# A change to a kernel

A Trainium2 kernel in raw Bass. Each change is traced through the code before it is run; then its result is given, and at the end why.

## The inputs

From the reference program:

~~~python
kernel_name = 'mk_vit_tower_cls_d1_tok_img768_r4_e5889c'
~~~

The reference program's inputs, by name, type and shape:

~~~text
x: float32 [32, 3, 128, 128]
cls_tok: float32 [1, 1, 192]
L0_tok_W_proj: float32 [192, 768]
L0_tok_b_proj: float32 [192]
L0_attn_W_Q: float32 [12, 192, 64]
L0_attn_b_Q: float32 [12, 64]
L0_attn_W_K: float32 [12, 192, 64]
L0_attn_b_K: float32 [12, 64]
L0_attn_W_V: float32 [12, 192, 64]
L0_attn_b_V: float32 [12, 64]
L0_attn_W_O: float32 [12, 64, 192]
L0_attn_b_O: float32 [192]
L0_ffn_gate_weight: float32 [8, 192]
L0_ffn_gate_bias: float32 [8]
L0_ffn_w1: float32 [8, 128, 192]
L0_ffn_w2: float32 [8, 192, 128]
L0_ffn_w3: float32 [8, 128, 192]
L0_ffn_sw1: float32 [128, 192]
L0_ffn_sw2: float32 [192, 128]
L0_ffn_sw3: float32 [128, 192]
~~~

## The kernel

This version passes the check below. Parts that the changes do not touch are left out, as marked.

~~~python
from contextlib import ExitStack
import concourse.bass as bass
from concourse import mybir
F32 = mybir.dt.float32
F32R = mybir.dt.float32r
ALU = mybir.AluOpType
ACT = mybir.ActivationFunctionType
AX_X = mybir.AxisListType.X
P = 128
HUGE = 3.0e38
IGNORE = -100000.0
LN_EPS = 1e-05
SUM_EPS = 1e-06
class Signal:
    def __init__(self, sem, per_group, before=0):
        self.sem, self.per_group, self.before = sem, per_group, before
    def at(self, g, n):
        return g * self.per_group + (self.before + n)
def vit_tower(nc, xt, w_proj, w_qkv, w_o, w_gate, w_ffn, w_2, b_heads, b_tokens, cls_rows, out):
    NG, _, KC, TG = xt.shape
    D = w_proj.shape[2]
    DR = D - P
    HP = w_o.shape[1]
    DH = 64
    HD = HP * P
    NE = w_2.shape[1]
    NR = NE - 1
    NQ = DH
    NK = NQ + 1
    IMG = TG // NQ
    NT = TG // P
    SC = 2 * NK
    NH2 = HP // 2
    VR = 64
    CB = HP
    NGRP = 4
    assert D == P + DR and DR == 64 and TG == 512 and NQ == 64
    with ExitStack() as ctx:
        def sb(name, shape, dt=F32):
            return ctx.enter_context(nc.sbuf_tensor(name, shape, dt))
        def over(base, first, name, shape, dt=F32):
            return nc.alloc_sbuf_tensor_at(name, shape, dt, offset=base + 4 * first)
        def sem(name):
            return ctx.enter_context(nc.semaphore(name))
        bank = [ctx.enter_context(nc.psum_tensor(f"bank{i}", [P, 512], F32)) for i in range(8)]
        ident = sb("ident", [P, P])
# ... lines 47 to 53 stand in the diff
        NW = w_qkv.shape[2]
        qkv_a = sb("qkv_a", [P, 2, NW], F32R)
        qkv_d = sb("qkv_d", [P, 2, NW], F32R)
        NF = w_ffn.shape[2]
        ffn_a = sb("ffn_a", [P, 2, NF], F32R)
        ffn_d = sb("ffn_d", [P, 2, NF], F32R)
        gate_a = sb("gate_a", [P, 2, NR], F32R)
        gate_d = sb("gate_d", [P, 2, NR], F32R)
        gate_raw = sb("gate_raw", [P, 2, NR])
        btok = sb("btok", [P, D + NR])
        bproj, gbias = btok[:, 0:D], btok[:, D:D + NR]
        bheads = sb("bheads", [P, 3, HP])
        bq, bk, bv = (bheads[:, n, :] for n in range(3))
        crows = sb("crows", [1, 2, D])
        c_row, bo = crows[:, 0, :], crows[:, 1, :]
# ... lines 69 to 75 stand in the diff
        h1 = sb("h1", [P, NT, D])
        xn = sb("xn", [P, NT, D])
        xa_hi = sb("xa_hi", [P, TG], F32R)
        xa_lo = sb("xa_lo", [P, TG], F32R)
        xd = sb("xd", [P, TG], F32R)
        n_q, n_v, n_pt, n_s = HP * TG, NT * HD, 2 * HP * P, 2 * 2 * HP * NK
# ... lines 82 to 87 stand in the diff
        smax = sb("smax", [P, 2, 2 * HP])
        rsum = sb("rsum", [P, 2, 2 * HP])
# ... lines 90 to 96 stand in the diff
        hid_lo = over(place_base, NE * TG, "hid_lo", [P, NE, TG], F32R)
        stats1 = sb("stats1", [P, NT, 6])
        mv1 = sb("mv1", [P, NT, 2])
        stats2 = sb("stats2", [P, NT, 6])
        mv2 = sb("mv2", [P, NT, 2])
        g_lg = sb("g_lg", [P, NT, 2 * NR])
        g_sc = sb("g_sc", [P, NT, NR])
        g_s = sb("g_s", [P, NT, NR])
# ... lines 105 to 118 left out
        vblk = silu[:].rearrange("p a t -> p (a t)")[:, 0:HP * VR].rearrange("p (j c) -> p j c", j=HP)
# ... lines 120 to 126 left out
        stage = over(place_base, n_q, "stage", [P, 3, 2, WT])
        assert 6 * WT <= n_v + n_pt
        d_cls, d_small, d_wo, d_w2, d_gate = (sem(n) for n in (
            "d_cls", "d_small", "d_wo", "d_w2", "d_gate"))
        d_first = [sem(f"d_first{i}") for i in range(KC // 2)]
        d_raw = [sem(f"d_raw{i}") for i in range(3)]
        x_loaded = sem("x_loaded")
        stored = sem("stored")
        consts = sem("consts")
        waited = sem("waited")
        pool_step = sem("pool_step")
        w_hi, w_lo = sem("w_hi"), sem("w_lo")
        f_hi, f_lo = sem("f_hi"), sem("f_lo")
        c_pe, c_act, c_dve, c_pool = sem("c_pe"), sem("c_act"), sem("c_dve"), sem("c_pool")
        tok_done = Signal(sem("tok_done"), NT)
        h0_done = Signal(sem("h0_done"), NT)
        ln1 = Signal(sem("ln1"), 2 * NT + 1)
        rstd1 = Signal(sem("rstd1"), 1)
        xn1 = Signal(sem("xn1"), NT)
        x1_turned = Signal(sem("x1_turned"), 2)
        x1_hi = Signal(sem("x1_hi"), 2)
        x1_lo = Signal(sem("x1_lo"), 2)
# ... lines 149 to 151 left out
        s_done = Signal(sem("s_done"), 2 * NT)
        s_masked = Signal(sem("s_masked"), 2 * NT)
        s_max = Signal(sem("s_max"), NT)
        s_shifted = Signal(sem("s_shifted"), NT)
        s_exp = Signal(sem("s_exp"), NT)
        s_sum = Signal(sem("s_sum"), 2 * NT)
        p_done = Signal(sem("p_done"), NT)
        p_turned = Signal(sem("p_turned"), 2 * NT)
# ... lines 160 to 167 stand in the diff
        x2_turned = Signal(sem("x2_turned"), 2)
        x2_hi = Signal(sem("x2_hi"), 2)
        x2_lo = Signal(sem("x2_lo"), 2)
        gate_done = Signal(sem("gate_done"), 1)
        NGS = 23
        gate_step = Signal(sem("gate_step"), NGS)
        g_exp = Signal(sem("g_exp"), 1)
        cw_turned = Signal(sem("cw_turned"), 1)
# ... lines 176 to 188 left out
        y_stored = Signal(stored, 32, before=32)
        A_, D_ = slice(0, P), slice(P, D)
        RW = 384
# ... lines 192 to 203 left out
        def qkv_third(i):
            n = (i + 1) % 3
            return slice(n * WT, (n + 1) * WT)
        def wait_apart(eng, semaphore, value):
            eng.wait_ge(semaphore, value)
            eng.sem_inc(waited, 1)
# ... lines 210 to 218 left out
        def _(sp):
            def third(i, w, c):
                sp.dma_start(stage[:, i, :, :], w[:, :, c]).then_inc(d_raw[i], 16)
            def first(i):
                c = slice(2 * i, 2 * i + 2)
                sp.dma_start(wproj[:, c, :], w_proj[:, c, :]).then_inc(d_first[i], 16)
                sp.dma_start(xg[:, c, :], xt[0][:, c, :]).then_inc(d_first[i], 16)
            sp.dma_start(crows[:], cls_rows).then_inc(d_cls, 16)
            first(0)
            third(0, w_qkv, qkv_third(0))
            third(1, w_qkv, qkv_third(1))
            first(1)
            third(2, w_qkv, qkv_third(2))
# ... lines 232 to 238 stand in the diff
                third(i, w_ffn, slice(i * WT, (i + 1) * WT))
            sp.dma_start(gate_raw[:], w_gate).then_inc(d_gate, 16)
            sp.dma_start(w2_raw[:, :, 1, :], w_2).then_inc(d_w2, 16)
            sp.wait_ge(tok_done.sem, tok_done.at(0, NT))
            sp.dma_start(xg[:], xt[1]).then_inc(x_loaded, 16)
            def store_group(g, t0=0, t1=NT):
                sp.wait_ge(y_kept.sem, y_kept.at(g, 2 * t1))
                for i in range(2):
                    dst = out[bass.ds(g * IMG + 2 * t0, 2 * (t1 - t0)), 1:1 + NQ, :].rearrange(
                        "(t i) q n -> i q t n", i=2)[i]
                    sp.dma_start(dst, h1[i * NQ:(i + 1) * NQ, t0:t1, :]).then_inc(stored, 16)
            with sp.Fori(0, NG - 2) as g:
                sp.wait_ge(tok_done.sem, tok_done.at(g + 1, NT))
                sp.dma_start(xg[:], xt[bass.ds(g + 2, 1)].rearrange("a p c t -> (a p) c t")
# ... lines 253 to 255 left out
            sp.wait_ge(c_dve, 18)
            sp.dma_start(out[:, 0, :].rearrange("(a b) n -> a b n", a=1),
# ... lines 258 to 260 left out
            sp.wait_ge(stored, 32 + NG * 32 + 32 + 16)
        @block.gpsimd
        def _(pool):
            steps = [0]
            def step(ins):
                ins.then_inc(pool_step, 1)
                steps[0] += 1
                pool.wait_ge(pool_step, steps[0])
            nc.gpsimd.memset(ones[:], 1.0)
            nc.gpsimd.memset(power[:], -0.5)
            nc.gpsimd.memset(vblk, 0.0)
# ... lines 272 to 276 left out
            step(nc.gpsimd.memset(ident[:], 0.0))
            step(nc.gpsimd.affine_select(out=ident[:], in_=ident[:], compare_op=ALU.not_equal, fill=1.0,
                                         base=0, pattern=[[-1, P]], channel_multiplier=1))
            nc.gpsimd.memset(const_row[:, CB:CB + 1], 1.0)
            step(nc.gpsimd.memset(pcls[:, :, :, CB:CB + 1].rearrange("p a b c -> p (a b) c"), 1.0))
            for h in range(2):
                m = causal[h * NQ:(h + 1) * NQ, 0:NQ]
                step(nc.gpsimd.affine_select(out=m, in_=m, compare_op=ALU.is_ge, fill=IGNORE,
                                             base=0, pattern=[[-1, NQ]], channel_multiplier=1))
# ... lines 286 to 294 left out
            step(nc.gpsimd.memset(oh, 0.0))
            step(nc.gpsimd.affine_select(out=oh, in_=oh, compare_op=ALU.not_equal, fill=1.0, base=0,
                                         pattern=[[-1, NR], [0, P]], channel_multiplier=1))
            step(nc.gpsimd.affine_select(out=oh, in_=oh, compare_op=ALU.not_equal, fill=1.0, base=-32,
# ... lines 299 to 302 left out
            for i in range(3):
                c = slice(i * WT, (i + 1) * WT)
                for n, w in enumerate((ffn_a, ffn_d)):
                    pool.wait_ge(f_hi, 2 * i + n + 1)
                    nc.gpsimd.tensor_tensor(w[:, 1, c], stage[:, i, n, :], w[:, 0, c].bitcast(F32),
                                            ALU.subtract).then_inc(f_lo, 1)
            pool.wait_ge(d_gate, 16)
            for n, w in enumerate((gate_a, gate_d)):
# ... lines 311 to 316 stand in the diff
                                    ALU.subtract).then_inc(f_lo, 1)
            def hidden_low(g, c):
                pool.wait_ge(f_up.sem, f_up.at(g, c + 1))
                e = expert(c)
                nc.gpsimd.tensor_tensor(hid_lo[:, e, :], hid[:, e, :], hid_hi[:, e, :].bitcast(F32),
                                        ALU.subtract).then_inc(f_low.sem, 1)
            def group(g):
                for t in range(NT):
# ... lines 325 to 330 left out
                    nc.gpsimd.tensor_tensor(pn[:, b], pr[:, :, 0:NQ],
                                            r.unsqueeze(2).to_broadcast([P, 2 * HP, NQ]), ALU.mult)
                    nc.gpsimd.tensor_tensor(
                        pcls[:, b, :, 0:HP].rearrange("p i j -> p j i"),
                        pr[:, :, NQ].rearrange("p (j i) -> p j i", i=2),
                        r.rearrange("p (j i) -> p j i", i=2), ALU.mult).then_inc(p_done.sem, 1)
            def rstd2_of(g):
                pool.wait_ge(ln2.sem, ln2.at(g, 2 * NT + 1))
# ... lines 339 to 351 left out
            pool.wait_ge(c_act, 14)
# ... lines 353 to 362 left out
        def _(pe):
            def embed(g, tiles):
                if tiles[0] == 0:
                    pe.wait_ge(x_loaded, g * 16)
                for t in tiles:
                    for c in range(KC):
                        mm = pe.matmul(bank[4 + t][:, 0:D], xg[:, c, t * P:(t + 1) * P], wproj[:, c, :],
                                       start=(c == 0), stop=(c == KC - 1))
                    mm.then_inc(tok_done.sem, 1)
            def embed_first(i):
                pe.wait_ge(d_first[i], 32)
                for c in (2 * i, 2 * i + 1):
                    for t in range(NT):
                        mm = pe.matmul(bank[4 + t][:, 0:D], xg[:, c, t * P:(t + 1) * P], wproj[:, c, :],
                                       start=(c == 0), stop=(c == KC - 1))
                        if c == KC - 1:
                            mm.then_inc(tok_done.sem, 1)
# ... lines 380 to 392 left out
            def qkv(g, chunks):
                for n in chunks:
# ... lines 395 to 399 left out
                    if n < 2 * HP:
                        parts = split_products(xa_hi[:], xa_lo[:], xd[:], qkv_a, qkv_d,
                                               slice(n * P, (n + 1) * P))
                        for i, (x, w) in enumerate(parts):
                            if n == 0 and i in (0, 2, 3):
                                wait_tokens(g, (0, None, 1, 2)[i], x1_hi, x1_lo)
                            mm = pe.matmul(dst[:], w, x, start=(i == 0), stop=(i == 4))
                    else:
                        t, half = divmod(n - 2 * HP, 2)
                        tok = slice(t * P, (t + 1) * P)
                        c0 = 2 * HD + half * (HD // 2)
                        parts = split_products(xa_hi[:, tok], xa_lo[:, tok], xd[:, tok], qkv_a, qkv_d,
                                               slice(c0, c0 + HD // 2))
                        for i, (x, w) in enumerate(parts):
                            mm = pe.matmul(dst[:, 0:HD // 2], x, w, start=(i == 0), stop=(i == 4))
                    mm.then_inc(qkv_done.sem, 1)
            def scores(g, t):
                dst = (bank[2], bank[3])
                if t == 0:
                    wait_apart(pe, qkv_kept.sem, qkv_kept.at(g, 2 * HP))
                for j in range(HP):
                    if t >= 1 and j % NH2 == 0:
                        wait_apart(pe, s_masked.sem, s_masked.at(g, 2 * (t - 1) + j // NH2 + 1))
                    for i in range(2):
                        c0 = ((j % NH2) * 2 + i) * NK
                        for h in range(2):
                            hs = slice(h * DH, (h + 1) * DH)
                            mm = pe.matmul(dst[j // NH2][hs, c0:c0 + NK], q[hs, j, t, i * NQ:(i + 1) * NQ],
                                           k[hs, j, 2 * t + i, :], start=True, stop=True)
                    if j % NH2 == NH2 - 1:
                        mm.then_inc(s_done.sem, 1)
            def turn_p(g, t):
                pe.wait_ge(p_done.sem, p_done.at(g, t + 1))
                for half in range(2):
                    if t >= 1:
                        pe.wait_ge(p_kept.sem, p_kept.at(g, 2 * (t - 1) + half + 1))
                    for j in range(NH2):
                        jj = half * NH2 + j
                        mm = pe.transpose(bank[4 + half][:, j * P:(j + 1) * P],
                                          pn[:, t % 2, 2 * jj:2 * jj + 2, :].rearrange("p i k -> p (i k)"),
                                          ident[:])
                    if half == 0:
                        for h in range(2):
                            hs = slice(h * NQ, (h + 1) * NQ)
                            for i in range(2):
                                c0 = NH2 * P + i * NQ
                                mm = pe.matmul(bank[4][h * 32:(h + 1) * 32, c0:c0 + NQ],
                                               pcls[hs, t % 2, i, :], ident[hs, hs], start=True, stop=True)
                    mm.then_inc(p_turned.sem, 1)
# ... lines 449 to 455 stand in the diff
                    for h in range(2):
                        for i in range(2):
                            ks = slice(i * NQ, (i + 1) * NQ)
                            mm = pe.matmul(bank[6 + i][h * DH:(h + 1) * DH, j * NQ:(j + 1) * NQ],
                                           v[ks, t, (2 * j + h) * DH:(2 * j + h + 1) * DH],
                                           pt[ks, t % 2, j, h * NQ:(h + 1) * NQ], start=True, stop=True)
# ... lines 462 to 472 stand in the diff
                    dst = bank[2][:, t * 2 * NR:(t + 1) * 2 * NR]
                    for i, (x, w) in enumerate(((xa_hi, gate_a), (xa_lo, gate_a), (xd, gate_d))):
                        if t == 0:
                            wait_tokens(g, i, x2_hi, x2_lo)
                        mm = pe.matmul(dst, x[:, tok], w[:].rearrange("p a e -> p (a e)"),
                                       start=(i == 0), stop=(i == 2))
                mm.then_inc(gate_done.sem, 1)
            def hidden(g, c):
# ... lines 481 to 483 left out
                for n, done in ((0, f1_done), (1, f3_done)):
# ... lines 485 to 489 left out
                    parts = split_products(xa_hi[:], xa_lo[:], xd[:], ffn_a, ffn_d, slice(c0, c0 + P))
                    for i, (x, w) in enumerate(parts):
                        mm = pe.matmul(bank[4 + 2 * n + c % 2][:], w, x, start=(i == 0), stop=(i == 4))
                    mm.then_inc(done.sem, 1)
# ... lines 494 to 501 left out
            def experts(g):
                for c in range(NE):
                    hidden(g, c)
                    if c == EARLY - 1:
                        pe.wait_ge(gate_step.sem, gate_base(g, NGS))
                        for t in range(NT):
                            mm = pe.matmul(bank[3][0:40, t * P:(t + 1) * P], cw[:, t, :], ident[:],
                                           start=True, stop=True)
                        mm.then_inc(cw_turned.sem, 1)
# ... lines 511 to 516 left out
            def down(g):
                for t in range(NT):
                    for n in range(NE):
# ... lines 520 to 526 left out
                        tok = slice(t * P, (t + 1) * P)
                        pe.matmul(y_bank(t)[:, 0:2 * D], hid_hi[:, e, tok],
                                  w2[:, e].rearrange("p a n -> p (a n)"), start=(n == 0), stop=False)
                        mm = pe.matmul(y_bank(t)[:, 0:D], hid_lo[:, e, tok], w2[:, e, 0, :],
                                       start=False, stop=(n == NE - 1))
                    mm.then_inc(y_done.sem, 1)
# ... lines 533 to 536 left out
            def class_columns(n):
                pe.matmul(bank[n][:, 0:2], c_xn[:, 0:P], ones[0:1, :], start=True, stop=True)
                pe.matmul(bank[n][:, 2:4], c_xn[:, P:2 * P], ones[0:1, :], start=True, stop=True
                          ).then_inc(c_pe, 1)
            def class_row(dst, w_a, w_d, c0):
                parts = split_products(c_a_hi[:, 0:1], c_a_lo[:, 0:1], c_d[:, 0:1], w_a, w_d,
                                       slice(c0, c0 + RW))
                for i, (x, w) in enumerate(parts):
                    mm = pe.matmul(dst[0:1, 0:RW], x, w, start=(i == 0), stop=(i == 4))
                return mm
            def turn_rows(dst, row, count):
                for n in range(count):
                    mm = pe.matmul(dst[:, 2 * n:2 * n + 2], row(n), ones[0:1, :], start=True, stop=True)
                mm.then_inc(c_pe, 1)
            def class_gate():
                for i, (x, w) in enumerate(((c_a_hi, gate_a), (c_a_lo, gate_a), (c_d, gate_d))):
                    mm = pe.matmul(bank[0][0:1, 256:256 + 2 * NR], x[:, 0:1],
                                   w[:].rearrange("p a e -> p (a e)"), start=(i == 0), stop=(i == 2))
                mm.then_inc(c_pe, 1)
            def class_ffn(n):
                if n == 0:
                    pe.wait_ge(p_kept.sem, p_kept.at(NG - 1, 2 * NT))
                if n >= 4:
                    pe.wait_ge(c_act, 7 + n - 3)
                class_row(bank[4 + n % 4], ffn_a, ffn_d, n * RW).then_inc(c_pe, 1)
# ... lines 562 to 564 left out
            def class_output():
                pe.wait_ge(c_dve, 16)
                for e in range(NE):
                    pe.matmul(bank[2][0:1, 0:2 * D], c_hid[:, 0, e:e + 1],
                              w2[:, e].rearrange("p a n -> p (a n)"), start=(e == 0), stop=False)
                    mm = pe.matmul(bank[2][0:1, 0:D], c_hid[:, 1, e:e + 1], w2[:, e, 0, :],
                                   start=False, stop=(e == NE - 1))
                mm.then_inc(c_pe, 1)
# ... lines 573 to 575 left out
            pe.wait_ge(c_act, 2)
            pe.wait_ge(c_dve, 5)
            embed_first(0)
            for n in range(2):
                for i in range(2):
                    pe.wait_ge(w_hi, 2 * n + 2)
                    pe.wait_ge(w_lo, 2 * n + 2)
                    mm = class_row(bank[2 * n + i], qkv_a, qkv_d, HD + (2 * n + i) * RW)
                if n == 1:
                    mm.then_inc(c_pe, 1)
                embed_first(n + 1)
            pe.wait_ge(c_act, 3)
            turn_rows(bank[0], lambda n: c_kv[:, n * P:(n + 1) * P], 2 * HP)
            turn(0, xn1, x1_turned, bank[2], bank[4])
# ... lines 590 to 596 stand in the diff
            pe.wait_ge(w_lo, 6)
            def attention(g):
# ... lines 599 to 606 stand in the diff
                    qkv(g, range(4, 6))
                    pe.wait_ge(c_act, 6)
                    pe.wait_ge(c_dve, 13)
                    class_gate()
                    qkv(g, range(6, 2 * HP))
                    pe.wait_ge(gate_step.sem, gate_step.at(g, 1))
                else:
                    qkv(g, range(2 * HP))
# ... lines 615 to 623 left out
                values(g, 0)
                turn_p(g, 1)
                scores(g, 3)
                project(g, 0)
                values(g, 1)
                turn_p(g, 2)
                project(g, 1)
                values(g, 2)
                turn_p(g, 3)
                project(g, 2)
                values(g, 3)
                if last(g):
                    class_ffn(0)
                    class_ffn(1)
                else:
                    embed(g + 1, [0])
                project(g, 3)
            def values_of(t):
                return range(2 * HP + 2 * t, 2 * HP + 2 * t + 2)
            with pe.Fori(0, NG - 1) as g:
                attention(g)
# ... lines 645 to 651 stand in the diff
                turn(g + 1, xn1, x1_turned, bank[4], bank[5])
                down(g)
            g = NG - 1
            attention(g)
            for n in range(2, NF // RW):
                class_ffn(n)
            turn(g, xn2, x2_turned, bank[0], bank[1])
            gate(g)
# ... lines 660 to 663 left out
        def _(act):
            def split_hi(g, turned, hi, from_a, from_d):
                act.wait_ge(turned.sem, turned.at(g, 1))
                nc.scalar.copy(xa_hi[:], from_a[:]).then_inc(hi.sem, 1)
                act.wait_ge(turned.sem, turned.at(g, 2))
                nc.scalar.copy(xd[0:DR, :], from_d[0:DR, :]).then_inc(hi.sem, 1)
            def keep_qkv(g, chunks):
                for n in chunks:
# ... lines 672 to 676 left out
                    elif n < 2 * HP:
                        ins = nc.scalar.activation(k[:, n - HP, :, 0:NQ],
                                                   src[:].rearrange("p (m c) -> p m c", c=NQ), ACT.Identity,
                                                   bias=bk[:, n - HP:n - HP + 1])
                    else:
                        if n == 2 * HP:
                            act.wait_ge(f_lo, 8)
                        t, half = divmod(n - 2 * HP, 2)
                        ins = nc.scalar.copy(v[:, t, half * (HD // 2):(half + 1) * (HD // 2)],
                                             src[:, 0:HD // 2])
                    ins.then_inc(qkv_kept.sem, 1)
            def exp(g, t):
                act.wait_ge(s_shifted.sem, s_shifted.at(g, t + 1))
                nc.scalar.activation(s[:, t % 2, :], s[:, t % 2, :], ACT.Exp).then_inc(s_exp.sem, 1)
            def keep_p(g, t):
# ... lines 692 to 704 stand in the diff
                v0 = 2 * HP
                if last(g):
                    keep_qkv(g, range(4))
                    class_hi(1, 6)
                    keep_qkv(g, range(4, 9))
                    act.wait_ge(gate_step.sem, gate_step.at(g, 2))
                    nc.scalar.activation(g_sc[0:1, 0, :], g_sc[0:1, 0, :], ACT.Exp, scale=-1.0
                                         ).then_inc(c_act, 1)
# ... lines 713 to 730 left out
            def experts(g):
                act.wait_ge(gate_step.sem, gate_base(g, 2))
                nc.scalar.activation(g_sc[:], g_sc[:], ACT.Exp, scale=-1.0).then_inc(g_exp.sem, 1)
                if last(g):
                    nc.scalar.activation(c_raw[:, :, 0, :], c_raw[:, :, 0, :], ACT.Silu).then_inc(c_act, 1)
                for c in range(NE):
# ... lines 737 to 743 left out
                    if c == EARLY - 1:
                        act.wait_ge(cw_turned.sem, cw_turned.at(g, 1))
                        nc.scalar.copy(cwt[:], bank[3][0:40, :]).then_inc(cw_hi.sem, 1)
                for n in weighed_after(NE - 1):
                    hidden_up(g, n)
            def hidden_up(g, c):
# ... lines 750 to 753 left out
                nc.scalar.copy(hid_hi[:, expert(c), :], hid[:, expert(c), :]
# ... lines 755 to 759 left out
            def class_hi(b, c_pe_step):
                act.wait_ge(c_pe, c_pe_step)
                nc.scalar.copy(c_a_hi[:], bank[b][:, 0:2]).then_inc(c_act, 1)
                nc.scalar.copy(c_d[:], bank[b][:, 2:4]).then_inc(c_act, 1)
            def expert_weights_hi(i):
                act.wait_ge(d_raw[i], 32)
                c = slice(i * WT, (i + 1) * WT)
                for n, w in enumerate((ffn_a, ffn_d)):
                    nc.scalar.copy(w[:, 0, c], stage[:, i, n, :]).then_inc(f_hi, 1)
            class_hi(0, 1)
            for i in range(3):
                act.wait_ge(d_raw[i], 16)
                for n, w in enumerate((qkv_a, qkv_d)):
                    nc.scalar.copy(w[:, 0, qkv_third(i)], stage[:, i, n, :]).then_inc(w_hi, 1)
            act.wait_ge(c_pe, 2)
            for n in range(4):
                ins = nc.scalar.copy(c_kv[:, n * RW:(n + 1) * RW], bank[n][0:1, 0:RW])
            ins.then_inc(c_act, 1)
            expert_weights_hi(0)
# ... lines 779 to 785 stand in the diff
                attention(g)
                split_hi(g, x2_turned, x2_hi, bank[0], bank[1])
                experts(g)
                split_hi(g + 1, x1_turned, x1_hi, bank[4], bank[5])
            g = NG - 1
            attention(g)
            for n in range(NF // RW):
                act.wait_ge(c_pe, 8 + n)
                nc.scalar.copy(c_ffn[:, n * RW:(n + 1) * RW], bank[4 + n % 4][0:1, 0:RW]).then_inc(c_act, 1)
# ... lines 795 to 797 left out
        def _(dve):
            def split_lo(g, hi, lo, from_a, from_d):
                dve.wait_ge(hi.sem, hi.at(g, 1))
                nc.vector.tensor_tensor(xa_lo[:], from_a[:], xa_hi[:].bitcast(F32), ALU.subtract
                                        ).then_inc(lo.sem, 1)
                dve.wait_ge(hi.sem, hi.at(g, 2))
                nc.vector.tensor_tensor(xd[DR:P, :], from_d[0:DR, :], xd[0:DR, :].bitcast(F32),
                                        ALU.subtract).then_inc(lo.sem, 1)
            def keep_h0(g, tiles):
                for t in tiles:
                    dve.wait_ge(tok_done.sem, tok_done.at(g, t + 1))
                    nc.vector.tensor_tensor(h0[:, t, :], bank[4 + t][:, 0:D], bproj, ALU.add
                                            ).then_inc(h0_done.sem, 1)
# ... lines 811 to 825 stand in the diff
                    nc.vector.bn_aggr(mv[:, t, :], stats[:, t, :]).then_inc(ln.sem, 1)
                dve.wait_ge(ln.sem, ln.at(g, 2 * NT))
                nc.vector.tensor_scalar(mv[:, :, 1], mv[:, :, 1], LN_EPS, None, ALU.add).then_inc(ln.sem, 1)
            def normalise(g, tiles, h, mv, rstd, normal):
                if tiles[0] == 0:
                    dve.wait_ge(rstd.sem, rstd.at(g, 1))
                for t in tiles:
                    m, r = mv[:, t, 0:1], mv[:, t, 1:2]
                    nc.vector.tensor_scalar(xn[:, t, :], h[:, t, :], m, r, ALU.subtract, ALU.mult
                                            ).then_inc(normal.sem, 1)
            def class_norm(row, n):
                nc.vector.bn_stats(c_stats[:], row).then_inc(c_dve, 1)
# ... lines 838 to 840 left out
                nc.vector.tensor_scalar(c_mv[:, 1:2], c_mv[:, 1:2], LN_EPS, None, ALU.add).then_inc(c_dve, 1)
                dve.wait_ge(c_pool, 1 if n == 0 else 2)
                m, r = c_mv[:, 0:1], c_mv[:, 1:2]
                nc.vector.tensor_scalar(c_xn[:, 0:P], row[:, 0:P], m, r, ALU.subtract, ALU.mult)
                nc.vector.tensor_scalar(c_xn[:, P:2 * P].rearrange("p (a b) -> p a b", a=2),
                                        row[:, P:D].unsqueeze(1).to_broadcast([1, 2, DR]), m, r,
                                        ALU.subtract, ALU.mult).then_inc(c_dve, 1)
            def masked_scores(g, t):
# ... lines 849 to 852 left out
                half_c = NH2 * SC
                for half in range(2):
                    dve.wait_ge(s_done.sem, s_done.at(g, 2 * t + half + 1))
                    nc.vector.scalar_tensor_tensor(
                        out=s[:, b, half * half_c:(half + 1) * half_c].rearrange("p (n c) -> p n c", c=NK),
                        in0=src[half][:, 0:half_c].rearrange("p (n c) -> p n c", c=NK),
                        scalar=float(DH) ** -0.5,
                        in1=causal[:].unsqueeze(1).to_broadcast([P, 2 * NH2, NK]),
# ... lines 861 to 865 left out
                nc.vector.tensor_tensor(sv, sv, smax[:, b, :].unsqueeze(2).to_broadcast([P, 2 * HP, NK]),
                                        ALU.subtract).then_inc(s_shifted.sem, 1)
            def sums(g, t):
                b = t % 2
                dve.wait_ge(s_exp.sem, s_exp.at(g, t + 1))
                nc.vector.tensor_reduce(rsum[:, b, :], s[:, b, :].rearrange("p (n c) -> p n c", c=NK),
                                        AX_X, ALU.add).then_inc(s_sum.sem, 1)
                dve.wait_ge(s_sum.sem, s_sum.at(g, 2 * t + 1))
                nc.vector.reciprocal(rsum[:, b, :], rsum[:, b, :]).then_inc(s_sum.sem, 1)
            def route(np, nt, logits, exp_done, at, between={}):
# ... lines 876 to 878 left out
                def step(ins):
                    ins.then_inc(gate_step.sem, 1)
                    done[0] += 1
                    if done[0] in between:
                        between[done[0]]()
                    dve.wait_ge(gate_step.sem, at(done[0]))
                def ranks(val, n, dst):
# ... lines 886 to 889 left out
                    step(nc.vector.tensor_tensor(eq, vi, vj, ALU.is_equal))
                    step(nc.vector.tensor_tensor(
                        eq, eq, earlier[0:np, 0:n, 0:n].unsqueeze(1).to_broadcast([np, nt, n, n]), ALU.mult))
                    step(nc.vector.tensor_tensor(cmp, cmp, eq, ALU.add))
                    step(nc.vector.tensor_reduce(dst, cmp, AX_X, ALU.add))
                step(nc.vector.tensor_copy(lg, logits))
                step(nc.vector.tensor_tensor(sc, lg[:, :, 0:NR], lg[:, :, NR:2 * NR], ALU.add))
                exp_done()
                step(nc.vector.tensor_scalar(sc, sc, 1.0, None, ALU.add))
                step(nc.vector.reciprocal(sc, sc))
                step(nc.vector.tensor_tensor(
                    ss, sc, gbias[0:np].unsqueeze(1).to_broadcast([np, nt, NR]), ALU.add))
                pairs = ss.rearrange("p t (a b) -> p t a b", b=2)
                step(nc.vector.tensor_tensor(gs, pairs[:, :, :, 0], pairs[:, :, :, 1], ALU.add))
                ranks(gs, NGRP, rank[:, :, 0:NGRP])
                step(nc.vector.tensor_scalar(gs, rank[:, :, 0:NGRP], 1.5, None, ALU.is_lt))
                step(nc.vector.tensor_tensor(pairs, pairs,
                                             gs.unsqueeze(3).to_broadcast([np, nt, NGRP, 2]), ALU.mult))
                step(nc.vector.tensor_scalar(gs, gs, 1.0, HUGE, ALU.subtract, ALU.mult))
                step(nc.vector.tensor_tensor(pairs, pairs,
                                             gs.unsqueeze(3).to_broadcast([np, nt, NGRP, 2]), ALU.add))
                ranks(ss, NR, rank)
                step(nc.vector.scalar_tensor_tensor(out=ss, in0=rank, scalar=1.5, in1=sc,
                                                    op0=ALU.is_lt, op1=ALU.mult))
                step(nc.vector.tensor_reduce(tot, ss, AX_X, ALU.add))
                step(nc.vector.tensor_scalar(tot, tot, SUM_EPS, None, ALU.add))
# ... lines 916 to 918 left out
            def weights(np, nt, ss, tot):
                for c in (0, 32):
                    ins = nc.vector.tensor_tensor(cw[0:np, 0:nt, c:c + NR], ss,
# ... lines 922 to 938 left out
            def keep_weights(g):
                dve.wait_ge(cw_turned.sem, cw_turned.at(g, 1))
                dve.wait_ge(cw_hi.sem, cw_hi.at(g, 1))
                nc.vector.tensor_tensor(cwt[32:40, :], bank[3][32:40, :], cwt[32:40, :].bitcast(F32),
                                        ALU.subtract).then_inc(cw_lo.sem, 1)
# ... lines 944 to 953 left out
            def experts(g):
                for c in range(2, NE):
                    if c == 8 and last(g):
                        dve.wait_ge(c_pe, 15)
                        nc.vector.tensor_tensor(c_out[:], bank[2][0:1, 0:D], c_h1[:], ALU.add
                                                ).then_inc(c_dve, 1)
                        dve.wait_ge(c_dve, 17)
                        nc.vector.tensor_tensor(c_out[:], bank[2][0:1, D:2 * D], c_out[:], ALU.add
# ... lines 962 to 967 left out
                    if c == 6 and last(g):
                        dve.wait_ge(c_pe, 14)
# ... lines 970 to 972 left out
                        nc.vector.tensor_tensor(c_hid[:, 1, :], cols, c_hid[:, 0, :].bitcast(F32),
                                                ALU.subtract).then_inc(c_dve, 1)
                    if not last(g):
                        if c == 3:
                            aggregate(g + 1, stats1, mv1, ln1)
                        if c in (4, 5):
                            normalise(g + 1, [c - 4], h0, mv1, rstd1, xn1)
                        if c == 7:
                            normalise(g + 1, [2, 3], h0, mv1, rstd1, xn1)
            def last_low(g):
                e = expert(NE - 1)
                dve.wait_ge(f_up.sem, f_up.at(g, NE))
                nc.vector.tensor_tensor(hid_lo[:, e, :], hid[:, e, :], hid_hi[:, e, :].bitcast(F32),
                                        ALU.subtract).then_inc(f_last.sem, 1)
            def keep_y(g):
                for t in range(NT):
                    dve.wait_ge(y_done.sem, y_done.at(g, t + 1))
                    for n in range(2):
                        nc.vector.tensor_tensor(h1[:, t, :], y_bank(t)[:, n * D:(n + 1) * D], h1[:, t, :],
                                                ALU.add).then_inc(y_kept.sem, 1)
# ... lines 993 to 998 left out
            def class_lo(b, act_step):
                dve.wait_ge(c_act, act_step)
                nc.vector.tensor_tensor(c_a_lo[:], bank[b][:, 0:2], c_a_hi[:].bitcast(F32), ALU.subtract)
                nc.vector.tensor_tensor(c_d[DR:P, :], bank[b][DR:P, 2:4], c_d[DR:P, :].bitcast(F32),
                                        ALU.subtract).then_inc(c_dve, 1)
            def weights_lo(i):
                c = qkv_third(i)
                for n, w in enumerate((qkv_a, qkv_d)):
                    dve.wait_ge(w_hi, 2 * i + n + 1)
                    nc.vector.tensor_tensor(w[:, 1, c], stage[:, i, n, :], w[:, 0, c].bitcast(F32),
                                            ALU.subtract).then_inc(w_lo, 1)
# ... lines 1010 to 1016 left out
            dve.wait_ge(c_pe, 3)
            kv = bank[0][:, 0:4 * HP].rearrange("p (j n) -> p j n", n=2)[:, :, 0]
            nc.vector.tensor_tensor(k[:, :, :, NQ], kv[:, 0:HP].unsqueeze(2).to_broadcast([P, HP, IMG]),
                                    bk.unsqueeze(2).to_broadcast([P, HP, IMG]), ALU.add
                                    ).then_inc(c_dve, 1)
            flat = vblk.rearrange("p j c -> p (j c)")
            dve.wait_ge(consts, 1)
            for h in range(2):
                hs = slice(h * DH, (h + 1) * DH)
                nc.vector.tensor_copy(flat[hs, 32 * h:32 * h + (HP - 1) * (VR + 1) + 1:VR + 1],
                                      kv[hs, HP:2 * HP])
# ... lines 1028 to 1038 stand in the diff
                normalise(g, range(NT), h1, mv2, rstd2, xn2)
                keep_h0(g + 1, [0, 1, 2])
                split_lo(g, x2_hi, x2_lo, bank[0], bank[1])
                gating(g)
                experts(g)
                last_low(g)
                split_lo(g + 1, x1_hi, x1_lo, bank[4], bank[5])
                keep_y(g)
            g = NG - 1
            dve.wait_ge(c_pe, 5)
            nc.vector.tensor_tensor(c_h1[:], bank[0][0:1, 0:D], c_row, ALU.add).then_inc(c_dve, 1)
# ... lines 1050 to 1052 left out
            dve.wait_ge(c_pe, 7)
            n, ss, tot = route(1, 1, bank[0][0:1, 256:256 + 2 * NR].rearrange("p (t c) -> p t c", t=1),
                               lambda: dve.wait_ge(c_act, 7), lambda n: gate_step.at(g, n))
# ... lines 1056 to 1060 left out
            normalise(g, range(NT), h1, mv2, rstd2, xn2)
# ... lines 1062 to 1066 left out
def kernel(x, cls_tok, L0_tok_W_proj, L0_tok_b_proj, L0_attn_W_Q, L0_attn_b_Q, L0_attn_W_K, L0_attn_b_K,
# ... lines 1068 to 1075 left out
    D = L0_tok_W_proj.shape[0]
# ... lines 1077 to 1092 left out
    arrays = {
# ... lines 1094 to 1096 left out
        "w_o": chunks(np.asarray(L0_attn_W_O).reshape(nh * dh, D)),
# ... lines 1098 to 1111 left out
~~~

## The check

Each version is built for the chip and then run in the instruction-level simulator with its race detector on. The run must end, and the outputs must be finite and agree with the reference within bounds. A version can fail by a data race, a semaphore race, a deadlock, NaN or inf, wrong values, a read of memory that it has not written, or a refusal by the build. The simulator fills memory that was never written with NaN and refuses most reads of bytes that still belong to an earlier tile.

## Change 1, to the kernel above

~~~diff
--- before.py
+++ after.py
@@ -47,7 +47,9 @@
         causal = sb("causal", [P, NK])
         onehot = sb("onehot", [40, NR, P], F32R)
         wproj = sb("wproj", [P, KC, D])
-        wo = sb("wo", [P, HP, D])
+        wo_base = nc.sbuf_base
+        wo = sb("wo", [P, HP, 2, D], F32R)
+        wo_raw = over(wo_base, 0, "wo_raw", [P, HP, 2, D])
         w2_base = nc.sbuf_base
         w2 = sb("w2", [P, NE, 2, D], F32R)
         w2_raw = over(w2_base, 0, "w2_raw", [P, NE, 2, D])
@@ -69,7 +71,7 @@
         ones = sb("ones", [P, 2])
         power = sb("power", [P, NT])
         const_row = sb("const_row", [1, VR])
-        vw = sb("vw", [VR, D])
+        vw = sb("vw", [P, 2, D], F32R)
         earlier = sb("earlier", [P, NR, NR])
         xg = sb("xg", [P, KC, TG])
         h0 = sb("h0", [P, NT, D])
@@ -82,6 +84,8 @@
         place_base = nc.sbuf_base
         sb("place", [P, max(n_q + n_v + n_pt + n_s, 2 * NE * TG)])
         q = over(place_base, 0, "q", [P, HP, NT, P])
+        z_hi = over(place_base, 0, "z_hi", [P, HP, NT, P], F32R)
+        z_lo = sb("z_lo", [P, HP, NT, P], F32R)
         k = sb("k", [P, HP, IMG, NK])
         v = over(place_base, n_q, "v", [P, NT, HD])
         s = over(place_base, n_q + n_v + n_pt, "s", [P, 2, 2 * HP * NK])
@@ -90,7 +94,7 @@
         pn = sb("pn", [P, 2, 2 * HP, NQ])
         pcls = sb("pcls", [P, 2, 2, 32])
         pt = over(place_base, n_q + n_v, "pt", [P, 2, HP, P])
-        pct = sb("pct", [VR, NT, P])
+        pct = sb("pct", [P, NT, P], F32R)
         silu = sb("silu", [P, 2, TG])
         hid = over(place_base, NE * TG, "hid", [P, NE, TG])
         hid_hi = over(place_base, 0, "hid_hi", [P, NE, TG], F32R)
@@ -160,8 +164,10 @@
         p_kept = Signal(sem("p_kept"), 2 * NT)
         z_done = Signal(sem("z_done"), 2 * NT)
         z_kept = Signal(sem("z_kept"), 2 * NT)
+        z_low = Signal(sem("z_low"), 2 * NT)
+        pc_low = Signal(sem("pc_low"), NT)
         wo_done = Signal(sem("wo_done"), NT)
-        h1_done = Signal(sem("h1_done"), NT)
+        h1_done = Signal(sem("h1_done"), 2 * NT)
         ln2 = Signal(sem("ln2"), 2 * NT + 1)
         rstd2 = Signal(sem("rstd2"), 1)
         xn2 = Signal(sem("xn2"), NT)
@@ -232,7 +238,7 @@
             first(2)
             sp.dma_start(btok[:], b_tokens.to_broadcast([P, D + NR])).then_inc(d_small, 16)
             sp.dma_start(bheads[:], b_heads).then_inc(d_small, 16)
-            sp.dma_start(wo[:], w_o).then_inc(d_wo, 16)
+            sp.dma_start(wo_raw[:, :, 1, :], w_o).then_inc(d_wo, 16)
             for i in range(3):
                 sp.wait_ge(w_hi, 2 * (i + 1))
                 sp.wait_ge(w_lo, 2 * (i + 1))
@@ -311,6 +317,10 @@
                 step(nc.gpsimd.tensor_copy(w[:, 0, :], gate_raw[:, n, :]))
                 nc.gpsimd.tensor_tensor(w[:, 1, :], gate_raw[:, n, :], w[:, 0, :].bitcast(F32),
                                         ALU.subtract).then_inc(f_lo, 1)
+            pool.wait_ge(c_pe, 4)
+            step(nc.gpsimd.tensor_copy(wo[:, :, 0, :], wo_raw[:, :, 1, :]))
+            nc.gpsimd.tensor_tensor(wo[:, :, 1, :], wo_raw[:, :, 1, :], wo[:, :, 0, :].bitcast(F32),
+                                    ALU.subtract).then_inc(f_lo, 1)
             pool.wait_ge(d_w2, 16)
             step(nc.gpsimd.tensor_copy(w2[:, :, 0, :], w2_raw[:, :, 1, :]))
             nc.gpsimd.tensor_tensor(w2[:, :, 1, :], w2_raw[:, :, 1, :], w2[:, :, 0, :].bitcast(F32),
@@ -449,7 +459,7 @@
             def values(g, t):
                 wait_apart(pe, qkv_kept.sem, qkv_kept.at(g, 2 * HP + 2 * t + 2))
                 if t >= 1:
-                    wait_apart(pe, z_kept.sem, z_kept.at(g, 2 * t))
+                    wait_apart(pe, z_low.sem, z_low.at(g, 2 * t))
                 for j in range(HP):
                     if j % NH2 == 0:
                         wait_apart(pe, p_kept.sem, p_kept.at(g, 2 * t + j // NH2 + 1))
@@ -462,11 +472,14 @@
                             if j == HP - 1 and h == 1:
                                 mm.then_inc(z_done.sem, 1)
             def project(g, t):
-                pe.wait_ge(z_kept.sem, z_kept.at(g, 2 * t + 2))
+                pe.wait_ge(z_low.sem, z_low.at(g, 2 * t + 2))
                 for j in range(HP):
-                    pe.matmul(bank[t][:, 0:D], q[:, j, t, :], wo[:, j, :], start=(j == 0), stop=False)
-                pe.matmul(bank[t][:, 0:D], pct[:, t, :], vw[:], start=False, stop=True
-                          ).then_inc(wo_done.sem, 1)
+                    pe.matmul(bank[t][:, 0:2 * D], z_hi[:, j, t, :], wo[:, j].rearrange("p a n -> p (a n)"),
+                              start=(j == 0), stop=False)
+                    pe.matmul(bank[t][:, 0:D], z_lo[:, j, t, :], wo[:, j, 0, :], start=False, stop=False)
+                pe.wait_ge(pc_low.sem, pc_low.at(g, t + 1))
+                pe.matmul(bank[t][:, 0:2 * D], pct[:, t, :], vw[:].rearrange("p a n -> p (a n)"),
+                          start=False, stop=True).then_inc(wo_done.sem, 1)
             def gate(g):
                 for t in range(NT):
                     tok = slice(t * P, (t + 1) * P)
@@ -590,7 +603,7 @@
             pe.wait_ge(d_wo, 16)
             pe.wait_ge(c_dve, 7)
             for j in range(HP):
-                pe.matmul(bank[3][0:VR, 0:D], vblk[:, j, :], wo[:, j, :], start=(j == 0), stop=False)
+                pe.matmul(bank[3][0:VR, 0:D], vblk[:, j, :], wo_raw[:, j, 1, :], start=(j == 0), stop=False)
             pe.matmul(bank[3][0:VR, 0:D], const_row[:], bo, start=False, stop=True).then_inc(c_pe, 1)
             pe.wait_ge(consts, 2)
             pe.wait_ge(w_hi, 6)
@@ -599,8 +612,10 @@
                 if last(g):
                     qkv(g, range(1))
                     pe.wait_ge(y_kept.sem, y_kept.at(g, 0))
-                    pe.matmul(bank[0][0:1, 0:D], ones[0:VR, 0:1], vw[:], start=True, stop=True
-                              ).then_inc(c_pe, 1)
+                    for n in range(2):
+                        mm = pe.matmul(bank[0][0:1, 0:D], ones[0:VR, 0:1], vw[0:VR, n, :].bitcast(F32),
+                                       start=(n == 0), stop=(n == 1))
+                    mm.then_inc(c_pe, 1)
                     qkv(g, range(1, 4))
                     pe.wait_ge(c_dve, 12)
                     class_columns(1)
@@ -645,7 +660,7 @@
                 embed(g + 1, [1, 2])
                 turn(g, xn2, x2_turned, bank[0], bank[1])
                 embed(g + 1, [3])
-                pe.wait_ge(f_lo, 9)
+                pe.wait_ge(f_lo, 10)
                 gate(g)
                 experts(g)
                 pe.wait_ge(silu_done.sem, silu_done.at(g, NE))
@@ -692,13 +707,13 @@
                 for half in range(2):
                     act.wait_ge(p_turned.sem, p_turned.at(g, 2 * t + half + 1))
                     if half == 0:
-                        nc.scalar.copy(pct[:, t, :], bank[4][0:VR, NH2 * P:(NH2 + 1) * P])
+                        nc.scalar.copy(pct[0:VR, t, :], bank[4][0:VR, NH2 * P:(NH2 + 1) * P])
                     nc.scalar.copy(pt[:, t % 2, half * NH2:(half + 1) * NH2, :].rearrange("p j c -> p (j c)"),
                                    bank[4 + half][:, 0:NH2 * P]).then_inc(p_kept.sem, 1)
             def keep_z(g, t):
                 for i in range(2):
                     act.wait_ge(z_done.sem, z_done.at(g, 2 * t + i + 1))
-                    nc.scalar.copy(q[:, :, t, i * NQ:(i + 1) * NQ],
+                    nc.scalar.copy(z_hi[:, :, t, i * NQ:(i + 1) * NQ],
                                    bank[6 + i][:, 0:HP * NQ].rearrange("p (j c) -> p j c", c=NQ)
                                    ).then_inc(z_kept.sem, 1)
             def attention(g):
@@ -779,7 +794,8 @@
             expert_weights_hi(1)
             split_hi(0, x1_turned, x1_hi, bank[2], bank[4])
             act.wait_ge(c_pe, 4)
-            nc.scalar.copy(vw[:], bank[3][0:VR, 0:D]).then_inc(c_act, 1)
+            nc.scalar.copy(vw[0:VR, 0, :], bank[3][0:VR, 0:D])
+            nc.scalar.copy(vw[VR:P, 0, :], bank[3][0:VR, 0:D]).then_inc(c_act, 1)
             expert_weights_hi(2)
             act.wait_ge(d_small, 32)
             with act.Fori(0, NG - 1) as g:
@@ -811,15 +827,29 @@
                 for t in tiles:
                     dve.wait_ge(h0_done.sem, h0_done.at(g, t + 1))
                     nc.vector.bn_stats(stats1[:, t, :], h0[:, t, :]).then_inc(ln1.sem, 1)
-            def keep_h1(g):
-                for t in range(NT):
-                    dve.wait_ge(wo_done.sem, wo_done.at(g, t + 1))
-                    if t == 0:
-                        dve.wait_ge(y_stored.sem, y_stored.at(g, 0))
-                    nc.vector.tensor_tensor(h1[:, t, :], bank[t][:, 0:D], h0[:, t, :], ALU.add
-                                            ).then_inc(h1_done.sem, 1)
-                    dve.wait_ge(h1_done.sem, h1_done.at(g, t + 1))
-                    nc.vector.bn_stats(stats2[:, t, :], h1[:, t, :]).then_inc(ln2.sem, 1)
+            def keep_h1(g, t):
+                dve.wait_ge(wo_done.sem, wo_done.at(g, t + 1))
+                if t == 0:
+                    dve.wait_ge(y_stored.sem, y_stored.at(g, 0))
+                nc.vector.tensor_tensor(h1[:, t, :], bank[t][:, 0:D], h0[:, t, :], ALU.add
+                                        ).then_inc(h1_done.sem, 1)
+                dve.wait_ge(h1_done.sem, h1_done.at(g, 2 * t + 1))
+                nc.vector.tensor_tensor(h1[:, t, :], bank[t][:, D:2 * D], h1[:, t, :], ALU.add
+                                        ).then_inc(h1_done.sem, 1)
+                dve.wait_ge(h1_done.sem, h1_done.at(g, 2 * t + 2))
+                nc.vector.bn_stats(stats2[:, t, :], h1[:, t, :]).then_inc(ln2.sem, 1)
+            def low_z(g, t):
+                for i in range(2):
+                    dve.wait_ge(z_kept.sem, z_kept.at(g, 2 * t + i + 1))
+                    img = slice(i * NQ, (i + 1) * NQ)
+                    nc.vector.tensor_tensor(z_lo[:, :, t, img],
+                                            bank[6 + i][:, 0:HP * NQ].rearrange("p (j c) -> p j c", c=NQ),
+                                            z_hi[:, :, t, img].bitcast(F32), ALU.subtract
+                                            ).then_inc(z_low.sem, 1)
+            def low_pc(g, t):
+                dve.wait_ge(p_kept.sem, p_kept.at(g, 2 * t + 1))
+                nc.vector.tensor_tensor(pct[VR:P, t, :], bank[4][0:VR, NH2 * P:(NH2 + 1) * P],
+                                        pct[0:VR, t, :].bitcast(F32), ALU.subtract).then_inc(pc_low.sem, 1)
             def aggregate(g, stats, mv, ln):
                 wait_apart(dve, ln.sem, ln.at(g, NT))
                 for t in range(NT):
@@ -1028,11 +1058,22 @@
             nc.vector.tensor_copy(vblk[:, :, CB], bv).then_inc(c_dve, 1)
             normalise(0, range(NT), h0, mv1, rstd1, xn1)
             split_lo(0, x1_hi, x1_lo, bank[2], bank[4])
+            dve.wait_ge(c_act, 4)
+            for h in range(2):
+                nc.vector.tensor_tensor(vw[h * VR:(h + 1) * VR, 1, :], bank[3][0:VR, 0:D],
+                                        vw[0:VR, 0, :].bitcast(F32), ALU.subtract)
             def attention(g):
                 for t in range(NT):
                     masked_scores(g, t)
                     sums(g, t)
-                keep_h1(g)
+                    if t == 2:
+                        low_pc(g, 0)
+                        low_z(g, 0)
+                for t in range(1, NT):
+                    low_pc(g, t)
+                    low_z(g, t)
+                    keep_h1(g, t - 1)
+                keep_h1(g, NT - 1)
                 aggregate(g, stats2, mv2, ln2)
             with dve.Fori(0, NG - 1) as g:
                 attention(g)
~~~

### Trace

1. The diff, in order.
- `wo` becomes F32R `[P, HP, 2, D]`, with `wo_raw` laid over it.
- `vw` becomes F32R `[P, 2, D]`.
- `z_hi` is laid over `q`, and `z_lo` is a new `sb` tensor `[P, HP, NT, P]`.
- `pct` grows from 64 to 128 partitions, F32R.
- New signals are `z_low` (8 per group) and `pc_low` (4). `h1_done` goes from 4 to 8.
- SP loads `wo_raw[:, :, 1, :]`.
- Pool waits `c_pe` 4, splits `wo`, and increments `f_lo`.
- `values` and `project` wait `z_low`. `project` also waits `pc_low` and writes 2D columns.
- The vblk matmul reads `wo_raw`. The class row uses two `vw` matmuls. The `f_lo` wait goes from 9 to 10.
- ACT writes `pct[0:VR]`, `z_hi` and both halves of `vw[:, 0]`.
- DVE gets `low_z`, `low_pc`, a two-step `keep_h1`, and the `vw` low parts.

2. Sizes. D = 128 + 64 = 192. The class rows cover `HD + 4 * 384 = 3 * HD`, so HD = 768 and HP = 6. Three `d_first` semaphores (`first(0..2)`) give KC = 6. `NGRP = 4` pairs give NR = 8, so NE = 9. `c_pe` 8 to 13 are the `class_ffn` steps, so NF = 6 * 384 = 2304. NW = 3 * 768 = 2304 and WT = 768. The assert `6 * WT <= n_v + n_pt` gives 4608 <= 3072 + 1536, which agrees.

3. Does the new space fit? Growth per partition is 4608 (`wo`) + 768 (`vw`) + 12288 (`z_lo`) = 17664 B. `pct` already reserved its bytes on all partitions. The sum of printed `sb` tensors, in bytes:
- ident 512, causal 260, onehot 4096, wproj 4608, wo 9216, w2 13824: 32516.
- qkv and ffn, four times 18432: 106244. Three gate tensors of 64: 106436.
- btok 800, bheads 72, crows 1536, ones 8, power 16, const_row 256, vw 1536, earlier 256: 110916.
- xg 12288: 123204. h0, h1, xn 9216: 132420. xa_hi, xa_lo, xd 6144: 138564.
- place max(9240, 9216) * 4 = 36960: 175524. z_lo 12288: 187812. k 6 * 8 * 65 * 4 = 12480: 200292.
- smax and rsum 192, pn 6144, pcls 512, pct 2048, silu 4096: 213284.
- stats and mv 256, g_lg 256, g_sc 128, g_s 128: 214052.

4. The Trainium skill's SBUF page gives 224 KiB active, less 16 KiB of descriptor scratch, about 208 KiB. The printed tensors alone reach 214052 B, more than 1,000 B over. `cwt`, `cw`, `c_kv`, `c_ffn` and the ranking scratch are declared on lines left out. They can only add, or lie over others. Before the change the same printed sum was 196388 B, so the passing version is consistent with this limit. The new `z_lo`, not placed over anything, is what takes the sum past it. The only doubt is whether the builder holds the full 16 KiB back here.

5. Wo split: does Pool's wait close a cycle? `pool.wait_ge(c_pe, 4)` comes after the ffn loop's wait for `f_hi` 6. ACT gives `f_hi` 5 and 6 only after its own `act.wait_ge(c_pe, 4)`. The value is already reached, so no cycle arises. The matmuls that read `wo_raw` precede the increment to 4, which closes the in-place overwrite. `f_lo` counts 6 + 2 + 1 + 1 = 10, which matches. ACT's `f_lo` 8 still means ffn plus gate.

6. Does `project(0, 0)` read `wo` before its low part exists? It has no `f_lo` wait of its own. Each Q7 core takes its queue in order, and the group's `p_done` instruction comes after both `wo` instructions. `turn_p` waits `p_done` before `project`. Closed.

7. Operands. `vw[VR:P, 0]` is copied from bank 3 rows 0 to 63 by ACT, and `vw[.., 1]` is written by DVE after `c_act` 4. PE's readers are `project` and, in the last group, the class row, all behind `pc_low` or later DVE work. `low_pc` and `low_z` have one PSUM and one SBUF input, within the one-PSUM-input rule. The products are hi*hi + lo*hi in columns 0:192 and the rest in 192:384, under 512 columns. The second add in `keep_h1` waits 2t+1 and `bn_stats` waits 2t+2, in a signal of 8. Closed.

8. Bank 6 and 7: `values(g, 1)` waits `z_low.at(g, 2)`, so DVE has read tile 0 before the overwrite. Closed. Where ACT places `keep_z(g, 0)` relative to `exp(g, 3)` is left out. DVE now needs `z_kept` for tile 0 before `masked_scores(g, 3)`, so that order stays undecided.

9. Bank 4: is `low_pc` finished before the next `turn_p`? `low_pc(g, 0)` reads `bank[4][0:VR, 384:512]` after `p_kept` 1, and it stands in DVE's program after `sums(g, 2)`. PE's order is `values(0)`, `turn_p(1)`, `scores(3)`, `project(0)`. `turn_p(g, 1)` waits `p_done` 2 and `p_kept` 1, which is ACT's reading only, then writes bank 4 including columns 384:512. `p_done` 2 needs `sums(1)`, not `sums(2)`. The first `pc_low` wait is in `project(0)`, after `turn_p(1)`. An unprinted old line cannot wait on a new signal.

10. Middle trip: `low_pc(g, 1)` against `turn_p(g, 2)`. `values(1)` waits `z_low` 2, which precedes `low_pc(1)` on DVE, and `project(0)` waits `pc_low` 1 only. This is open again. The last tile meets the next group's bank 4 users only after `project(3)` waits `pc_low` 4. So a race on bank 4 exists for tiles 0 to 2, with PE writing what DVE still has to read.

11. Weighing. Two faults stand. The bank 4 race between `low_pc` and `turn_p` would show in the simulator. The space total is met earlier, while the tensors are being allocated: 214052 B printed, plus unseen ones, against about 208 KiB. With a 208 KiB budget the build stops first. If the builder granted more, the race would be the first failure. The forecast is a refusal for lack of space.

Verdict before the run: the build refuses it (chance of passing: 3 in 100).

### Result

The version failed with a data race.

~~~text
PsumBankConflict: PSUM bank conflict (core 0): PE WRITE(bank3) and the earlier DVE READ(bank3) both use PSUM bank 3, partitions 0-31, and nothing orders them: the earlier instruction is DVE instruction #40 and engine PE is only synchronized with DVE instructions through #38.
Prior Instruction I-2578 : DVE TensorTensor out=[dt.float32r@vw_set+24768:[[384, 64], [1, 192]]] in=[dt.float32@bank3_set:[[512, 64], [1, 192]], dt.float32@vw_set:[[384, 64], [1, 192]]] op=AluOpType.subtract 
Current Instruction I-551 :  PE Matmult out=[dt.float32@bank3_set:[[512, 64], [1, 65]]] in=[dt.float32@k_set+1560:[[3120, 64], [1, 65]], dt.float32@q_51_set+1536:[[3072, 64], [1, 64]]] start_tensor_calc=True stop_tensor_calc=True tile_size=(64, 64) tile_position=(0, 0) 
~~~

## Trying a fix

PE writes bank 3 with `start=True`: `scores(0, 0)`, j = 3, whose k offset 1560 is 3 * 520. DVE #40, the `h == 1` subtract into `vw[VR:P, 1, :]`, may still read `bank[3][0:VR, 0:D]`. PE knows DVE only through #38, `split_lo`'s last `x1_lo`. The added `vw` subtracts follow it and signal nothing; step 7 checked only `vw`'s readers. A repair must let PE count both before `attention`; a new semaphore leaves the `c_dve` totals alone. The same slip is `low_pc` on bank 4: steps 9 and 10 found `turn_p`, but `embed(g + 1, [0])` and `class_ffn(0)` also write bank 4 before `project(g, 3)` waits `pc_low`. Waits in `turn_p` and after `values(g, 3)` cover every tile.

~~~diff
--- before.py
+++ after.py
@@ -141,4 +141,5 @@
         pool_step = sem("pool_step")
         w_hi, w_lo = sem("w_hi"), sem("w_lo")
+        vw_split = sem("vw_split")
         f_hi, f_lo = sem("f_hi"), sem("f_lo")
         c_pe, c_act, c_dve, c_pool = sem("c_pe"), sem("c_act"), sem("c_dve"), sem("c_pool")
@@ -443,4 +444,6 @@
                 for half in range(2):
                     if t >= 1:
+                        if half == 0:
+                            wait_apart(pe, pc_low.sem, pc_low.at(g, t))
                         pe.wait_ge(p_kept.sem, p_kept.at(g, 2 * (t - 1) + half + 1))
                     for j in range(NH2):
@@ -609,4 +612,5 @@
             pe.wait_ge(w_hi, 6)
             pe.wait_ge(w_lo, 6)
+            pe.wait_ge(vw_split, 2)
             def attention(g):
                 if last(g):
@@ -648,4 +652,5 @@
                 project(g, 2)
                 values(g, 3)
+                wait_apart(pe, pc_low.sem, pc_low.at(g, NT))
                 if last(g):
                     class_ffn(0)
@@ -1062,5 +1067,5 @@
             for h in range(2):
                 nc.vector.tensor_tensor(vw[h * VR:(h + 1) * VR, 1, :], bank[3][0:VR, 0:D],
-                                        vw[0:VR, 0, :].bitcast(F32), ALU.subtract)
+                                        vw[0:VR, 0, :].bitcast(F32), ALU.subtract).then_inc(vw_split, 1)
             def attention(g):
                 for t in range(NT):
~~~

`vw_split` reaches 2 only after both DVE reads of bank 3, and their inputs come from PE work before the wait, so no cycle arises there. The `pc_low` waits put every later bank 4 write behind `low_pc`. The new risk is a deadlock: `turn_p(g, 1)` now depends on `sums(g, 2)`, and `turn_p(g, 2)` on `sums(g, 3)`, while ACT's order of `exp` and `keep_p` is left out. The likely pipelined order permits both, so a pass is favoured. Chance of passing: 77 in 100.

The patched version passed the check.

The passing run shows no data race and not the deadlock that the try named as a risk; the patched version was not run on a chip. It cures the bank 3 fault. That fault asks only that a wait covering both reads stand before `scores(0, 0)` writes bank 3; the place before `attention`, which the try called a must, is earlier than that. The `pc_low` hunks close a gap that the code shows, but no run tested them alone. Given up: `qkv` in group 0 now waits for both `vw` subtractions, and PE waits for `low_pc` before reusing bank 4.

## Why change 1 failed

The deciding rule is the message's and that of the Trainium skill's PSUM page: accesses by two engines to one bank and quadrant must be ordered. Before the change only ACT copied `vw` from bank 3. That copy stood before `keep_qkv` in ACT's in-order queue, so the `qkv_kept` wait in `scores` covered it. By that page an overlap on a chip raises `PSUM_COLLISION` and the read mostly returns wrong data, so the hazard is real.

The trace in hindsight. Step 7 missed the fault. It named bank 3 as the source of ACT's copy only, passed over the two DVE subtractions that read the same bank, asked only who reads `vw`, and closed. It never asked who next writes bank 3. `dst = (bank[2], bank[3])`, the sole `qkv_kept` wait at t == 0 and the missing `then_inc` showed it.

Step 4 decided the forecast. The sum of step 3, 214052 B, recounts correctly, but step 4 took "about 208 KiB" as the builder's limit. The kernel built and ran, so the builder disagrees with that figure here. Step 11 was also wrong to say that, given more space, the bank 4 race would be the first failure: the bank 3 conflict was reported first.

Steps 9 and 10 found by the code a second race, `low_pc` against `turn_p`; no message names it. Step 10 wrongly cleared the last tile: `values(g, 3)` guarantees only `low_z(g, 2)`, and a bank 4 write follows it before `project(g, 3)`. The patched version closes both gaps. Its run also ended, so the order that step 8 left undecided causes no deadlock.

To carry over. When a change gives another engine an access to a PSUM bank, find the accesses of other engines to the same bank and quadrant before and after it, and check that waits order the new access with each of them, directly or through another engine. A wait that covered the old reader need not cover the new one.
